# A change to a kernel

A Trainium2 kernel in Tile for eight cores. Each change is traced through the code before it is run; then its result is given, and at the end why.

## The inputs

From the reference program:

~~~python
kernel_name = 'mk_seq_preln_d1_jaxref_r4_4c3b13'
_drawn_inputs = setup_float32
def setup_float32(seed: int=0):
    np.random.seed(seed)
    _w = jnp.asarray
    def _L0_attn_setup():
        import jax, jax.numpy as jnp
        import numpy as np
        B, L, D = (8, 1024, 256)
        EPS = 1e-05
        key = jax.random.key(0)
        ks = jax.random.split(key, 8)
        s = 0.02
        return {'x': jax.random.normal(ks[0], (B, L, D), dtype=jnp.float32), 'decay': jnp.full((D,), 0.9, dtype=jnp.float32), 'Wr': jax.random.normal(ks[1], (D, D), dtype=jnp.float32) * s, 'br': jnp.zeros((D,), dtype=jnp.float32), 'Wg': jax.random.normal(ks[2], (D, D), dtype=jnp.float32) * s, 'bg': jnp.zeros((D,), dtype=jnp.float32), 'Wo': jax.random.normal(ks[3], (D, D), dtype=jnp.float32) * s, 'bo': jnp.zeros((D,), dtype=jnp.float32), 'ln_w': jnp.ones((D,), dtype=jnp.float32), 'ln_b': jnp.zeros((D,), dtype=jnp.float32)}
    _L0_attn_in = _L0_attn_setup()
    def _L0_ffn_setup():
        import jax, jax.numpy as jnp
        import numpy as np
        NUM_HEADS = 16
        TOP_K = 2
        key = jax.random.key(0)
        ks = jax.random.split(key, 5)
        B, S, D, E = (4, 512, 256, 8)
        scale = 0.02
        return {'x': jax.random.normal(ks[0], (B, S, D), dtype=jnp.float32), 'W_qkv': jax.random.normal(ks[1], (D, 3 * D), dtype=jnp.float32) * scale, 'b_qkv': jnp.zeros((3 * D,), dtype=jnp.float32), 'W_gate': jax.random.normal(ks[2], (D, E), dtype=jnp.float32) * scale, 'b_gate': jnp.zeros((E,), dtype=jnp.float32), 'W_experts': jax.random.normal(ks[3], (E, D, D), dtype=jnp.float32) * scale, 'b_experts': jnp.zeros((E, D), dtype=jnp.float32)}
    _L0_ffn_in = _L0_ffn_setup()
    _d = {'L0_attn_x': _L0_attn_in['x'], 'L0_attn_decay': _L0_attn_in['decay'], 'L0_attn_Wr': _L0_attn_in['Wr'], 'L0_attn_br': _L0_attn_in['br'], 'L0_attn_Wg': _L0_attn_in['Wg'], 'L0_attn_bg': _L0_attn_in['bg'], 'L0_attn_Wo': _L0_attn_in['Wo'], 'L0_attn_bo': _L0_attn_in['bo'], 'L0_attn_ln_w': _L0_attn_in['ln_w'], 'L0_attn_ln_b': _L0_attn_in['ln_b'], 'L0_ffn_W_qkv': _L0_ffn_in['W_qkv'], 'L0_ffn_b_qkv': _L0_ffn_in['b_qkv'], 'L0_ffn_W_gate': _L0_ffn_in['W_gate'], 'L0_ffn_b_gate': _L0_ffn_in['b_gate'], 'L0_ffn_W_experts': _L0_ffn_in['W_experts'], 'L0_ffn_b_experts': _L0_ffn_in['b_experts']}
    _x0 = _d['L0_attn_x']
    _d['L0_attn_x'] = jax.random.normal(jax.random.fold_in(jax.random.key(0), 1), (4, 2048, 256), dtype=_x0.dtype)
    del _x0
    return _d
def setup_float32(seed=0):
    import zlib
    import numpy as np
    out = dict(_drawn_inputs(seed))
    spreads = {'L0_attn_decay': (0.8999999761581421, 0.2),
     'L0_attn_br': (0.0, 0.1),
     'L0_attn_bg': (0.0, 0.447),
     'L0_attn_bo': (0.0, 0.1),
     'L0_attn_ln_w': (1.0, 0.2),
     'L0_attn_ln_b': (0.0, 0.1),
     'L0_ffn_b_qkv': (0.0, 0.1),
     'L0_ffn_b_gate': (0.0, 0.1),
     'L0_ffn_b_experts': (0.0, 0.349)}
    factors = {}
    for name, (base, spread) in spreads.items():
        noise = np.random.default_rng([zlib.crc32(name.encode()), seed]).standard_normal(out[name].shape)
        drawn = base * np.exp(spread * noise) if base else spread * noise
        out[name] = jnp.asarray(drawn.astype(out[name].dtype))
    for name, factor in factors.items():
        out[name] = (out[name] * factor).astype(out[name].dtype)
    return out
def setup_inputs():
    return {k: jnp.asarray(v).astype(jnp.bfloat16) for k, v in setup_float32(0).items()}
~~~

## The kernel

This version passes the check below. Parts that the changes do not touch are left out, as marked.

~~~python
from collections import deque
from contextlib import ExitStack
import numpy as np
from concourse import bass, mybir
BF = mybir.dt.bfloat16
F32 = mybir.dt.float32
ACT = mybir.ActivationFunctionType
OP = mybir.AluOpType
AX = mybir.AxisListType
ENG = mybir.EngineType
NC = 8
NB = 4
L = 2048
D = 256
TOK = L // NC
W = 64
T = TOK + W
H = 16
HD = 16
VW = 17
E = 8
EPS = 1e-5
NFLAG = 12
TIGHT = 2.0 ** -5
WIDE = 15.0
ITERS = 3
STEP = 3
SLOT = 1340
HOLD = -1
def input_shard_spec():
    return {}
def kernel(tc, ins, outs):
# ... lines 33 to 46 left out
    with ExitStack() as st:
        wp = st.enter_context(tc.sbuf_pool(name="work", bufs=2))
# ... lines 49 to 54 left out
        def big_psum(shape, dtype):
            n = 1
            for k in shape[1:]:
                n *= k
            t = scp.tile([128, 1536 if dtype == F32 else 3072], dtype, name="sc")
            a = t[:, 0:n]
            if len(shape) == 3:
                a = a.rearrange("p (a b) -> p a b", a=shape[1])
            return a
        def small_psum(shape, dtype):
            return mp.tile(shape, dtype, name="m")[:]
        identf = cp.tile([128, 128], F32, name="identf")
        ident = cp.tile([128, 128], BF, name="ident")
        g.memset(identf[:], 0.0)
        g.affine_select(out=identf[:], in_=identf[:], compare_op=OP.not_equal, fill=1.0, base=0, pattern=[[-1, 128]], channel_multiplier=1)
        nhalf = cp.tile([128, 3], F32, name="nhalf")
        v.memset(nhalf[:], -0.5)
        ones = cp.tile([1, 128], BF, name="ones")
        v.memset(ones[:], 1.0)
        v.tensor_copy(ident[:], identf[:])
        zeros = cp.tile([128, VW], BF, name="zeros")
        v.memset(zeros[:], 0.0)
        def load_x(b):
            xt = cp.tile([128, 2, D], BF, name="xt%d" % b)
            nc.sync.dma_start(out=xt[:], in_=x[b, bass.ds(pid * TOK, TOK), :].rearrange("(t p) d -> p t d", p=128))
            xw = cp.tile([W, D], BF, name="xw%d" % b)
            nc.sync.dma_start(out=xw[:], in_=x[b, bass.ds((pid * TOK + (L - W)) % L, W), :])
            return xt, xw
        def row(ap):
            return ap.rearrange("(o n) -> o n", o=1)
        wg = cp.tile([128, 2, D], BF, name="wg")
        wr = cp.tile([128, 2, D], BF, name="wr")
        wo = cp.tile([128, 2, D], BF, name="wo")
        def load_sq(t, n):
            nc.scalar.dma_start(out=t[:], in_=ins["L0_attn_" + n][:, :].rearrange("(c p) d -> p c d", p=128))
        cols = cp.tile([128, 5, 2], BF, name="cols")
        def load_col(e, i, n):
            e.dma_start(out=cols[:, i, :], in_=ins["L0_attn_" + n][:].rearrange("(c p) -> p c", p=128))
# ... lines 93 to 98 left out
        rmask = cp.tile([128, 1], F32, name="rmask")
# ... lines 100 to 102 left out
        eo = cp.tile([128, 2], F32, name="eo")
        nc.gpsimd.dma_start(out=eo[:], in_=eo_d[:, :])
        load_sq(wo, "Wo")
        wqkv = cp.tile([128, 2, 768], BF, name="wqkv")
        nc.sync.dma_start(out=wqkv[:], in_=ins["L0_ffn_W_qkv"][:, :].rearrange("(c p) n -> p c n", p=128))
        rows = cp.tile([1, 4, D], BF, name="rows")
# ... lines 109 to 111 left out
        wgate = cp.tile([128, 2, E], BF, name="wgate")
        nc.sync.dma_start(out=wgate[:], in_=ins["L0_ffn_W_gate"][:, :].rearrange("(c p) e -> p c e", p=128))
        bgate = cp.tile([1, E], BF, name="bgate")
        nc.sync.dma_start(out=bgate[:], in_=row(ins["L0_ffn_b_gate"][:]))
        bexp = cp.tile([E + 1, D], BF, name="bexp")
        nc.sync.dma_start(out=bexp[0:E, :], in_=ins["L0_ffn_b_experts"][:, :])
        nc.sync.dma_start(out=bexp[E:E + 1, :], in_=row(ins["L0_ffn_b_qkv"][2 * D:3 * D]))
        cTs = [cp.tile([E + 1, TOK], BF, name="cT%d" % i) for i in range(2)]
        wexp = cp.tile([128, 2, E, D], BF, name="wexp")
# ... lines 121 to 123 left out
        marks = cp.tile([128, NC, 2], F32, name="marks")
        g.memset(marks[:], 1.0)
        good = cp.tile([1, 1], mybir.dt.int32, name="good")
        avt = avp.tile([128, 2 * TOK], F32, name="avt")
        colf = cp.tile([128, 5, 2], F32, name="colf")
        br = colf[:, 2]
        bgh = cp.tile([128, 2], F32, name="bgh")
        th0 = cp.tile([128, 2], F32, name="th0")
        df = cp.tile([128, 2], F32, name="df")
        om2 = cp.tile([128, 2], F32, name="om2")
        om2m = cp.tile([128, 2], F32, name="om2m")
        dfb = cp.tile([128, 2, T], F32, name="dfb")
        qkbf = cp.tile([128, 4], F32, name="qkbf")
        qkbe = cp.tile([128, 2, 2], F32, name="qkbe")
        wgT = cp.tile([128, 2, D], BF, name="wgT")
        wrT = cp.tile([128, 2, D], BF, name="wrT")
        woT = cp.tile([128, 2, D], BF, name="woT")
        wot1 = cp.tile([128, 2, D], BF, name="wot1")
        woc = cp.tile([128, 2, D], BF, name="woc")
        crow = cp.tile([128, D], F32, name="crow")
        meanm = cp.tile([128, 128], BF, name="meanm")
        lnbb = cp.tile([128, 2, 128], BF, name="lnbb")
        wqk = cp.tile([128, 2, 4, 128], BF, name="wqk")
        bqk = cp.tile([1, 4, 128], BF, name="bqk")
        def transpose_weight(src, dst, scale=1.0):
            ps = big_psum([128, 2, D], BF)
            for c in range(2):
                for k in range(2):
                    pe.transpose(ps[:, c, k * 128:(k + 1) * 128], src[:, k, c * 128:(c + 1) * 128], ident[:])
            s.activation(dst[:], ps, ACT.Copy, scale=scale)
        def setup_decay():
            v.tensor_copy(colf[:, 0:3], cols[:, 0:3])
            s.activation(th0[:], colf[:, 0], ACT.Tanh, scale=0.5)
            v.tensor_scalar(bgh[:], colf[:, 1], 0.5, None, OP.mult)
            v.tensor_scalar(om2[:], th0[:], -0.25, 0.25, OP.mult, OP.add)
            v.tensor_scalar(om2m[:], om2[:], rmask[:], None, OP.mult)
            v.tensor_scalar(df[:], th0[:], 0.5, 0.5, OP.mult, OP.add)
            for c in range(2):
                g.tensor_copy(dfb[:, c, :], df[:, c:c + 1].to_broadcast([128, T]))
        def setup_wo():
            transpose_weight(wo, woT)
            g.tensor_copy(colf[:, 3:5], cols[:, 3:5])
            g.memset(meanm[:], 1.0 / D)
            for c in range(2):
                s.activation(wot1[:, c, :], woT[:, c, :], ACT.Copy, scale=colf[:, 3, c:c + 1])
                g.tensor_copy(lnbb[:, c, :], cols[:, 4, c:c + 1].to_broadcast([128, 128]))
            yield
            ps = small_psum([128, 2, D], F32)
            for c in range(2):
                pe.matmul(ps[:, 0, 0:D], lhsT=meanm[:], rhs=wot1[:, c, :], start=(c == 0), stop=(c == 1))
            for c in range(2):
                pe.matmul(ps[:, 1, 0:D], lhsT=lnbb[:, c, :], rhs=woT[:, c, :], start=(c == 0), stop=False)
            pe.matmul(ps[:, 1, 0:D], lhsT=ones[:], rhs=rows[:, 0, :], start=False, stop=True)
            s.activation(crow[:], ps[:, 1, 0:D], ACT.Copy)
            for c in range(2):
                v.tensor_tensor(woc[:, c, :], wot1[:, c, :], ps[:, 0, 0:D], OP.subtract)
                yield
        def setup_qk():
# ... lines 182 to 189 left out
            for a in range(4):
                pe.matmul(ps[:, a:a + 1], lhsT=bqk[:, a, :], rhs=ones[:, 0:1], start=True, stop=True)
            s.activation(qkbf[:], ps, ACT.Copy)
            for e in range(2):
                g.tensor_scalar(qkbe[:, e, :], qkbf[:, 0:2], eo[:, e:e + 1], None, OP.mult)
# ... lines 195 to 198 left out
        def spin(n):
            if "to" not in warm:
                warm["to"] = small_psum([128, 512], F32)
            for _ in range(n):
                pe.matmul(warm["to"], lhsT=ident[:], rhs=wg[:].rearrange("p a b -> p (a b)"), start=True, stop=True)
        def rsqrt(var, n):
            a = wp.tile([128, n], F32, name="rsa%d" % n)
            v.tensor_scalar(a[:], var, EPS, None, OP.add)
            r = wp.tile([128, n], F32, name="rsr%d" % n)
            g.tensor_tensor(r[:], a[:], nhalf[:, 0:n], OP.pow)
            return r
        def layer1(b, S):
            first = b == 0
            psum = big_psum if first else small_psum
            def pair(shape):
                if first:
                    return [psum(shape, F32) for _ in range(2)]
                t = psum([128, 2, shape[1]], F32)
                return [t[:, 0, :], t[:, 1, :], t]
            xt, xw = xs[b]
            stt = wp.tile([128, 3, 6], F32, name="st1")
            mv = wp.tile([128, 3, 2], F32, name="mv1")
            g.memset(mv[:], 1.0)
            for i in range(2):
                v.bn_stats(stt[:, i, :], xt[:, i, :])
            v.bn_stats(stt[0:W, 2, :], xw[:])
            for i in range(2):
                v.bn_aggr(mv[:, i, :], stt[:, i, :])
            v.bn_aggr(mv[0:W, 2, :], stt[0:W, 2, :])
            rstd = rsqrt(mv[:, :, 1], 3)
            yield 0, 1600, 900, 1
            xn = wp.tile([128, 3, D], BF, name="xn1")
            for i in (0, 1, 2):
                n = 128 if i < 2 else W
                src = xt[:, i, :] if i < 2 else xw[:]
                v.tensor_scalar(xn[0:n, i, :], src, mv[0:n, i, 0:1], rstd[0:n, i:i + 1], OP.subtract, OP.mult)
            yield 0, 500
            xT = wp.tile([128, 2, T], BF, name="xT1")
            ps = psum([128, 2, T], BF)
            for c in range(2):
                cs = slice(c * 128, (c + 1) * 128)
                for i in range(2):
                    pe.transpose(ps[:, c, W + i * 128:W + (i + 1) * 128], xn[:, i, cs], ident[:])
                pe.transpose(ps[:, c, 0:W], xn[0:W, 2, cs], ident[0:W, 0:W])
            for c in range(2):
                if first and c == 1:
                    s.activation(xT[:, c, :], ps[:, c, :], ACT.Copy)
                else:
                    v.tensor_copy(xT[:, c, :], ps[:, c, :])
            yield 300, 500
            a = wp.tile([128, 2, T], F32, name="a")
            th = wp.tile([128, 2, T], F32, name="th")
            u = wp.tile([128, 2, T], F32, name="u")
            hs = [wp.tile([128, 2, T + 1], BF, name="h%d" % i) for i in range(2)]
            for h in hs:
                g.memset(h[:, :, 0:1], 0.0)
            for c in range(2):
                cs = slice(c * 128, (c + 1) * 128)
                zp = psum([128, T], F32)
                for k in range(2):
                    pe.matmul(zp, lhsT=wgT[:, k, cs], rhs=xT[:, k, :], start=(k == 0), stop=(k == 1))
                if not first:
                    zs = wp.tile([128, T], F32, name="zs%d" % c)
                    v.tensor_copy(zs[:], zp)
                    zp = zs[:]
                    yield 270, 400, SLOT + 500, 1
                s.activation(th[:, c, :], zp, ACT.Tanh, bias=bgh[:, c:c + 1], scale=0.5)
                v.tensor_scalar(a[:, c, 0:W], th[:, c, 0:W], om2m[:, c:c + 1], om2m[:, c:c + 1], OP.mult, OP.add)
                if first:
                    s.activation(a[:, c, W:T], th[:, c, W:T], ACT.Identity, bias=om2[:, c:c + 1], scale=om2[:, c:c + 1])
                else:
                    v.tensor_scalar(a[:, c, W:T], th[:, c, W:T], om2[:, c:c + 1], om2[:, c:c + 1], OP.mult, OP.add)
                v.scalar_tensor_tensor(u[:, c, :], xT[:, c, :], br[:, c:c + 1], a[:, c, :], OP.subtract, OP.mult)
                yield 0, 900, 300, c
            for c in range(2):
                v.tensor_tensor_scan(hs[0][:, c, 1:T + 1], dfb[:, c, :], u[:, c, :], 0.0, OP.mult, OP.add)
            yield 0, 1450, 0
            cur = hs[0]
            for it in range(ITERS):
                new = hs[(it + 1) % 2]
                if it == ITERS - 1:
                    xc = wp.tile([128, 2, D], F32, name="xc")
                    g.tensor_tensor(xc[:], xt[:], crow[:, None, :].to_broadcast([128, 2, D]), OP.add)
                if first:
                    pts = [psum([128, T], F32) for _ in range(2)]
                    for k in range(2):
                        for c, pt in enumerate(pts):
                            if k == 0:
                                pe.matmul(pt, lhsT=ident[:], rhs=xT[:, c, :], start=True, stop=False)
                            pe.matmul(pt, lhsT=wrT[:, k, c * 128:(c + 1) * 128], rhs=cur[:, k, 0:T], start=False, stop=(k == 1))
                for c in range(2):
                    cs = slice(c * 128, (c + 1) * 128)
                    if first:
                        pt = pts[c]
                    else:
                        pt = psum([128, T], F32)
                        pe.matmul(pt, lhsT=ident[:], rhs=xT[:, c, :], start=True, stop=False)
                        for k in range(2):
                            pe.matmul(pt, lhsT=wrT[:, k, cs], rhs=cur[:, k, 0:T], start=False, stop=(k == 1))
                    v.scalar_tensor_tensor(u[:, c, :], pt, br[:, c:c + 1], a[:, c, :], OP.subtract, OP.mult)
                    if c == 0 and not first:
                        yield 400, 480
                for c in range(2):
                    v.tensor_tensor_scan(new[:, c, 1:T + 1], dfb[:, c, :], u[:, c, :], 0.0, OP.mult, OP.add)
                yield 400, 1950, 0, 0, 480
                cur = new
            if first:
                setup_qk()
            yp = psum([128, 2, D], BF)
            for i in range(2):
                for c in range(2):
                    pe.transpose(yp[:, i, c * 128:(c + 1) * 128], cur[:, c, W + 1 + i * 128:W + 1 + (i + 1) * 128], ident[:])
            sty = wp.tile([128, 2, 6], F32, name="sty")
            mvy = wp.tile([128, 2, 2], F32, name="mvy")
# ... lines 313 to 318 left out
            x1 = wp.tile([128, 2, D], F32, name="x1")
            st2 = wp.tile([128, 2, 6], F32, name="st2")
            mv2 = wp.tile([128, 2, 2], F32, name="mv2")
            ops = pair([128, D])
            for i, op in enumerate(ops[0:2]):
                for c in range(2):
                    pe.matmul(op, lhsT=cur[:, c, W + 1 + i * 128:W + 1 + (i + 1) * 128], rhs=woc[:, c, :], start=(c == 0), stop=(c == 1))
            for i, op in enumerate(ops[0:2]):
                v.scalar_tensor_tensor(x1[:, i, :], op, rstdy[:, i:i + 1], xc[:, i, :], OP.mult, OP.add)
            for i in range(2):
                v.bn_stats(st2[:, i, :], x1[:, i, :])
            for i in range(2):
                v.bn_aggr(mv2[:, i, :], st2[:, i, :])
            rstd2 = rsqrt(mv2[:, :, 1], 2)
            yield 520, 1800, 800, 1, 830
            xn2 = wp.tile([128, 2, D], BF, name="xn2")
            for i in range(2):
                v.tensor_scalar(xn2[:, i, :], x1[:, i, :], mv2[:, i, 0:1], rstd2[:, i:i + 1], OP.subtract, OP.mult)
            yield 0, 450
            tp = psum([128, 2, TOK], BF)
            for c in range(2):
                for i in range(2):
                    pe.transpose(tp[:, c, i * 128:(i + 1) * 128], xn2[:, i, c * 128:(c + 1) * 128], ident[:])
            xT2 = wp.tile([128, 2, TOK], BF, name="xT2")
            for c in range(2):
                if first and c == 1:
                    s.activation(xT2[:, c, :], tp[:, c, :], ACT.Copy)
                else:
                    v.tensor_copy(xT2[:, c, :], tp[:, c, :])
            yield 220, 450
            vpay = wp.tile([128, 2 * H * VW], BF, name="vpay")
            v3 = vpay[:, 0:2 * H * VW].rearrange("p (a h w) -> p a h w", a=2, h=H)
            g.memset(v3[:, :, :, HD:HD + 1], 1.0)
            kpay = wp.tile([128, 2, TOK], BF, name="kpay")
            kps = pair([128, TOK])
            for gr, kp in enumerate(kps[0:2]):
                for c in range(2):
                    pe.matmul(kp, lhsT=wqk[:, c, 2 + gr, :], rhs=xT2[:, c, :], start=(c == 0), stop=(c == 1))
            for gr, kp in enumerate(kps[0:2]):
                if not first:
                    if gr == 0:
                        v.tensor_tensor(kpay[:], kps[2], qkbf[:, 2:4, None].to_broadcast([128, 2, TOK]), OP.add)
                elif gr == 1:
                    s.activation(kpay[:, gr, :], kp, ACT.Identity, bias=qkbf[:, 2 + gr:3 + gr])
                else:
                    v.tensor_scalar(kpay[:, gr, :], kp, qkbf[:, 2 + gr:3 + gr], None, OP.add)
            if not first:
                yield 520, 620
            kall = kvp.tile([128, NC, 2, TOK], BF, name="kall")
            vall = kvp.tile([128, NC, 2 * H * VW], BF, name="vall")
            def values():
                vps = pair([128, D])
                for i, vp in enumerate(vps[0:2]):
                    for c in range(2):
                        pe.matmul(vp, lhsT=xT2[:, c, i * 128:(i + 1) * 128], rhs=wqkv[:, c, 2 * D:3 * D], start=(c == 0), stop=(c == 1))
                for i, vp in enumerate(vps[0:2]):
                    if not first:
                        if i == 0:
                            v.tensor_copy(v3[:, :, :, 0:HD], vps[2].rearrange("p i (h w) -> p i h w", h=H))
                    elif i == 1:
                        s.activation(v3[:, i, :, 0:HD], vp.rearrange("p (h w) -> p h w", h=H), ACT.Copy)
                    else:
                        v.tensor_copy(v3[:, i, :, 0:HD], vp.rearrange("p (h w) -> p h w", h=H))
            if not first:
                values()
            with tc.collective(replica_groups=group, shared_outs=[kall[:], vall[:]], sems=2) as cc:
                ksem, vsem = cc.sems
                cc.remote_dma_broadcast_einops(kall[:].rearrange("p r a b -> p r (a b)"), kpay[:].rearrange("p a b -> p (a b)"), remote_sem=ksem, repeat="R p f -> S p R f")
                if first:
                    values()
                cc.remote_dma_broadcast_einops(vall[:], vpay[:], remote_sem=vsem, repeat="R p f -> S p R f")
# ... lines 390 to 392 left out
            q2 = kvp.tile([128, 2, 2, TOK], BF, name="q2")
            qps = pair([128, TOK])
            for gr, qp in enumerate(qps[0:2]):
                for c in range(2):
                    pe.matmul(qp, lhsT=wqk[:, c, gr, :], rhs=xT2[:, c, :], start=(c == 0), stop=(c == 1))
            for gr, qp in enumerate(qps[0:2]):
                for e in range(2):
                    if not first:
                        if gr == 0:
                            v.scalar_tensor_tensor(q2[:, e], qps[2], eo[:, e:e + 1], qkbe[:, e, :, None].to_broadcast([128, 2, TOK]), OP.mult, OP.add)
                    elif e == 1:
                        s.activation(q2[:, e, gr, :], qp, ACT.Identity, bias=qkbe[:, 1, gr:gr + 1], scale=eo[:, 1:2])
                    else:
                        v.tensor_scalar(q2[:, e, gr, :], qp, qkbf[:, gr:gr + 1], eo[:, e:e + 1], OP.add, OP.mult)
            S.update(x1=x1, xT2=xT2, kall=kall, vall=vall, q2=q2, kpay=kpay, h=cur, hp=hs[(ITERS + 1) % 2])
            yield 520, 1250
        def moe(b, S):
            xT2, x1 = S["xT2"], S["x1"]
            gp = small_psum([128, 2, E], F32)
            for i in range(2):
                for c in range(2):
                    pe.matmul(gp[:, i, :], lhsT=xT2[:, c, i * 128:(i + 1) * 128], rhs=wgate[:, c, :], start=(c == 0), stop=False)
                pe.matmul(gp[:, i, :], lhsT=ones[:], rhs=bgate[:], start=False, stop=True)
            lg = wp.tile([128, 2, E], F32, name="lg")
            v.tensor_copy(lg[:], gp)
            top = wp.tile([128, 2, 8], F32, name="top")
            for i in range(2):
                v.max(top[:, i, :], lg[:, i, :])
            ex = wp.tile([128, 2, E], F32, name="ex")
            v.tensor_tensor(ex[:], lg[:], top[:, :, 0:1].to_broadcast([128, 2, E]), OP.subtract)
            msk = wp.tile([128, 2, E], F32, name="msk")
            v.tensor_tensor(msk[:], lg[:], top[:, :, 1:2].to_broadcast([128, 2, E]), OP.is_ge)
            yield 60, 650, 1400, 1, 100
            s.activation(ex[:], ex[:], ACT.Exp)
            sm = wp.tile([128, 2], F32, name="sm")
            v.tensor_reduce(sm[:], ex[:], AX.X, OP.add)
            v.tensor_tensor(ex[:], ex[:], msk[:], OP.mult)
            v.reciprocal(sm[:], sm[:])
            cf = wp.tile([128, 2, E], F32, name="cf")
            v.tensor_tensor(cf[:], ex[:], sm[:, :, None].to_broadcast([128, 2, E]), OP.mult)
            cb = wp.tile([128, 2, E], BF, name="cb")
            v.tensor_copy(cb[:], cf[:])
            yield 0, 750, 500
            tp = small_psum([E, 2, 128], BF)
            for i in range(2):
                pe.transpose(tp[:, i, :], cb[:, i, :], ident[:])
            cT = cTs[b % 2]
            v.tensor_copy(cT[0:E, :].rearrange("e (a b) -> e a b", a=2), tp)
            yield 110, 220
            mps = small_psum([128, 2, D], F32)
# ... lines 443 to 445 left out
            base = wp.tile([128, 2, D], F32, name="base")
            v.tensor_tensor(base[:], mps, x1[:], OP.add)
            S["base"] = base
            yield 214, 620
            for e in range(0, E, 2):
                for i in range(2):
                    mps = small_psum([128, 2 * D], F32)
                    for c in range(2):
                        pe.matmul(mps, lhsT=xT2[:, c, i * 128:(i + 1) * 128], rhs=wexp[:, c, e:e + 2, :].rearrange("p e d -> p (e d)"), start=(c == 0), stop=(c == 1))
                    for k in range(2):
                        v.scalar_tensor_tensor(base[:, i, :], mps[:, k * D:(k + 1) * D], cf[:, i, e + k:e + k + 1], base[:, i, :], OP.mult, OP.add)
                    yield 520, 950, -900
            S["moe"] = True
        def quad_out(S, q):
            avs = wp.tile([128, TOK], BF, name="avs")
            v.tensor_copy(avs[:], avt[:, (q % 2) * TOK:(q % 2 + 1) * TOK])
            yield 0, 350
            tp = small_psum([128, 2, 128], BF)
            for i in range(2):
                pe.transpose(tp[:, i, :], avs[:, i * 128:(i + 1) * 128], ident[:])
            tv = tp.rearrange("p i (j w) -> p i j w", j=4)
            rec = wp.tile([128, 2, 4, 1], F32, name="rec")
            v.reciprocal(rec[:], tv[:, :, :, HD:HD + 1])
            on = wp.tile([128, 2, 4 * HD], F32, name="on%d" % q)
# ... lines 470 to 475 left out
            part = t[:, :, lo:lo + 64]
            v.tensor_tensor(part, on[:], S["base"][:, :, q * 64:(q + 1) * 64], OP.add)
            S["done"] = S.get("done", 0) + 1
            yield 0, 220
        def flags(b, S):
            yield 0, 1, 10 * SLOT, 1
            f = S["flags"] = wp.tile([128, NFLAG], BF, name="flags")
# ... lines 483 to 485 left out
            dh = wp.tile([128, 2, T], BF, name="dh")
            g.tensor_tensor(dh[:], h[:, :, 1:T + 1], hp[:, :, 1:T + 1], OP.subtract)
            yield 0, 1, 3000, 1
            v.tensor_reduce(f[:, 4:6], dh[:], AX.X, OP.max, apply_absolute_value=True)
# ... lines 490 to 497 left out
            fall = wp.tile([128, NC, NFLAG], BF, name="fall")
# ... lines 499 to 506 left out
            if b == NB - 1:
                sb = wp.tile([128, 2 * NC], BF, name="marksb")
# ... lines 509 to 511 left out
                low = wp.tile([1, 1], F32, name="low")
                v.tensor_reduce(low[:], col, AX.X, OP.add)
                v.tensor_scalar(good[:], low[:], 32.0, None, OP.mult)
                yield 60, 300, 0
        def judge(fl):
            lim = wp.tile([128, NC, 2], F32, name="lim")
            v.tensor_scalar(lim[:], fl[:, :, 6:8], TIGHT, 1e-30, OP.mult, OP.add)
            ok = wp.tile([128, NC, 2], F32, name="ok")
            v.tensor_tensor(ok[:], fl[:, :, 4:6], lim[:], OP.is_le)
            v.tensor_tensor(marks[:], marks[:], ok[:], OP.mult)
            yield
            jump = wp.tile([128, 2, NC - 1, 2], F32, name="jump")
            v.tensor_tensor(jump[:, 0], fl[:, 0:NC - 1, 0:2], fl[:, 1:NC, 2:4], OP.subtract)
            v.tensor_tensor(jump[:, 1], fl[:, 1:NC, 2:4], fl[:, 0:NC - 1, 0:2], OP.subtract)
            for k in range(2):
                v.tensor_tensor(ok[:, 0:NC - 1], jump[:, k], lim[:, 0:NC - 1], OP.is_le)
                v.tensor_tensor(marks[:, 0:NC - 1], marks[:, 0:NC - 1], ok[:, 0:NC - 1], OP.mult)
            yield
            big = wp.tile([128, NC // 2, 4], F32, name="big")
# ... lines 531 to 537 left out
        def gather(b, src, lo, hi):
            n = hi - lo
            oall = wp.tile([128, NC, 2 * n], BF, name="oall%d" % n)
            with tc.collective(replica_groups=group, shared_outs=[oall[:]], sems=1) as cc:
                (recv,) = cc.sems
                cc.remote_dma_broadcast_einops(oall[:], src[:].rearrange("p i d -> p (i d)"), remote_sem=recv, repeat="R p f -> S p R f")
                cc.wait_inc(recv, 16, acquire=[oall[:]])
            nc.sync.dma_start(out=out[b, :, lo:hi].rearrange("(r i p) d -> p (r i) d", i=2, p=128), in_=oall[:].rearrange("p r (i d) -> p (r i) d", i=2))
        def finish(b, S):
            for n, t in S["ob"]:
                while S.get("done", 0) < n:
                    yield 0, 0, 0, 1
                gather(b, t, D * n // 4 - t.shape[2], D * n // 4)
            yield 0, 0, 0, 1
        states = [dict() for _ in range(NB)]
        l1 = layer1(0, states[0])
        next(l1)
        setup_decay()
        transpose_weight(wg, wgT)
        for _ in range(4):
            next(l1)
        transpose_weight(wr, wrT, -1.0)
        for _ in range(2):
            next(l1)
        swo = setup_wo()
        next(swo)
        next(l1)
        next(swo)
        next(l1)
        next(swo)
        for _ in l1:
            pass
        spin(4)
        steps = []
        for b in range(NB):
            for q in range(4):
                tiles = [(r, j) for r in range(NC) for j in range(4)]
                for t0 in range(0, len(tiles), STEP):
                    steps.append((b, q, tiles[t0:t0 + STEP]))
        scs, prs = {}, {}
        def qk(n, busy=0):
            b, q, part = steps[n]
            gr, e = divmod(q, 2)
            S = states[b]
            sc = scs[n] = scp.tile([128, STEP, 512], F32, name="sc")
            for _ in range(busy):
                pe.matmul(sc[:, 0, :], lhsT=ident[:], rhs=wqkv[:, 0, 0:512], start=True, stop=True)
            for i in range(2):
                for k, (r, j) in enumerate(part):
                    js = slice(32 * j, 32 * j + 32)
                    pe.matmul(sc[:, k, i * TOK:(i + 1) * TOK], lhsT=S["kall"][js, r, gr, i * 128:(i + 1) * 128], rhs=S["q2"][js, e, gr, :], start=(i == 0), stop=(i == 1), tile_position=(32 * j, 0), skip_group_check=True)
        def exp(n):
            m = len(steps[n][2])
            pr = prs[n] = pp.tile([128, STEP, 512], BF, name="pr")
            s.activation(pr[:, 0:m, :], scs.pop(n)[:, 0:m, :], ACT.Exp, scale=0.25)
        def av(n, busy=0):
            b, q, part = steps[n]
            pr = prs.pop(n)
            for i in range(2):
                for _ in range(i * busy):
                    j = part[0][1]
                    pe.matmul(avt[32 * j:32 * j + VW, (q % 2) * TOK:(q % 2 + 1) * TOK], lhsT=zeros[:], rhs=wqkv[:, 0, 0:TOK], start=False, stop=False, tile_position=(0, 32 * j), skip_group_check=True)
                for k, (r, j) in enumerate(part):
                    h = q * 4 + j
                    vv = states[b]["vall"][:, r, (i * H + h) * VW:(i * H + h + 1) * VW]
                    pe.matmul(avt[32 * j:32 * j + VW, (q % 2) * TOK:(q % 2 + 1) * TOK], lhsT=vv, rhs=pr[:, k, i * TOK:(i + 1) * TOK], start=(r == 0 and i == 0), stop=(r == NC - 1 and i == 1), tile_position=(0, 32 * j), skip_group_check=True)
        class Work:
            def __init__(self, gen, light=False):
                self.gen, self.ready, self.light = gen, 0, light
        urgent, l1q, moeq, lowq = [], [], [], []
        plan = {"dve": 0, "bank": 0, "held": None}
        def advance(qu, w, now):
            try:
                y = next(w.gen)
            except StopIteration:
                qu.remove(w)
                return 0
            cost, dve, lat, w.light, evac = y + (0, 0, y[1])[len(y) - 2:]
            if cost == HOLD:
                plan["held"] = w
                plan["more"] = 1
                w.ready = now + SLOT + 1
                return dve
            if plan["held"] is w:
                plan["held"], plan["bank"] = None, now + 600
                plan["more"] = 2
            start = max(plan["dve"], now + cost + 100)
            if dve:
                plan["dve"] = start + dve
            w.ready = start + dve + lat if dve else now + 1
            if cost:
                plan["bank"] = start + evac
            return cost
        def background(now):
            spent = 0
            for qu, n in ((urgent, 9), (l1q, 1), (moeq, 1), (lowq, 1)):
                for w in qu[0:n]:
                    while w in qu and w.ready <= now:
                        if not w.light and plan["held"] is not w and (spent or plan["held"] or plan["bank"] > now + 40):
                            break
                        spent += advance(qu, w, now)
            return spent
        spent = 300
        turn, done_av = False, 0
        qk(0)
        qk(1)
        spin(3)
        for n, (b, q, part) in enumerate(steps):
            if n == 0 or steps[n - 1][0] != b:
                if b + 1 < NB:
                    states[b]["ob"] = [(4, wp.tile([128, 2, D], BF, name="ob"))]
                else:
                    states[b]["ob"] = [(3, wp.tile([128, 2, 192], BF, name="ob3")), (4, wp.tile([128, 2, 64], BF, name="ob1"))]
# ... lines 651 to 660 left out
            if n + 2 < len(steps):
                qk(n + 2, 2 if pause else 0)
                if n == 0:
                    spin(4)
                    warm.clear()
            turn = False
            most = n if n + 1 == len(steps) else n - 1
            fill = plan.pop("more", 0) + (2 if spent < 200 or n < 8 else 1 if spent < 400 else 0)
            while not pause and not turn and done_av <= most and (done_av < most + 2):
                k = done_av
# ... lines 671 to 676 left out
            spent = background(n * SLOT)
        now = len(steps) * SLOT
        while urgent or moeq or lowq:
            now += SLOT
            background(now)
    def safe():
        N = NB * L
        xf = x.rearrange("b l d -> (b l) d")
        of = out.rearrange("b l d -> (b l) d")
        x1d = nc.dram_tensor("x1_all", [N, D], F32)[:, :]
# ... lines 687 to 689 left out
        with ExitStack() as st:
# ... lines 691 to 694 left out
            hT = kp.tile([128, 2, N], BF, name="s_hT")
            heads = kp.tile([128, 8], F32, name="s_heads")
            nc.sync.dma_start(out=heads[:], in_=head_d[:, :])
            ones5 = kp.tile([1, 512], BF, name="s_ones")
            v.memset(ones5[:], 1.0)
            def norm(src, dst, rstd_only=False):
                stt = sp.tile([128, 6], F32, name="s_st")
                mv = sp.tile([128, 2], F32, name="s_mv")
                v.bn_stats(stt[:], src)
                v.bn_aggr(mv[:], stt[:])
                r = sp.tile([128, 1], F32, name="s_r")
                v.tensor_scalar(mv[:, 1:2], mv[:, 1:2], EPS, None, OP.add)
                g.tensor_tensor(r[:], mv[:, 1:2], nhalf[:, 0:1], OP.pow)
                if dst is not None:
                    v.tensor_scalar(dst, src, mv[:, 0:1], r[:], OP.subtract, OP.mult)
                return r
            def flip(src, dst):
                tp = ps.tile([128, 2, 128], BF, name="s_tp")
                for c in range(2):
                    pe.transpose(tp[:, c, :], src[:, c * 128:(c + 1) * 128], ident[:])
                v.tensor_copy(dst, tp[:])
            with tc.sbuf_pool(name="s_rec", bufs=1) as rp:
                xT = rp.tile([128, 2, N], BF, name="s_xT")
                a = rp.tile([128, 2, N], F32, name="s_a")
                with tc.For_i(0, N, 128) as i:
                    xt = sp.tile([128, D], BF, name="s_x")
                    nc.sync.dma_start(out=xt[:], in_=xf[bass.ds(i, 128), :])
                    xn = sp.tile([128, D], BF, name="s_xn")
                    norm(xt[:], xn[:])
                    flip(xn, xT[:, :, bass.ds(i, 128)])
                with tc.For_i(0, N, 512) as i:
                    for c in range(2):
                        zp = ps.tile([128, 512], F32, name="s_mm")
                        for k in range(2):
                            pe.matmul(zp[:], lhsT=wgT[:, k, c * 128:(c + 1) * 128], rhs=xT[:, k, bass.ds(i, 512)], start=(k == 0), stop=(k == 1))
                        th = sp.tile([128, 512], F32, name="s_th")
                        s.activation(th[:], zp[:], ACT.Tanh, bias=bgh[:, c:c + 1], scale=0.5)
                        v.tensor_scalar(a[:, c, bass.ds(i, 512)], th[:], om2[:, c:c + 1], om2[:, c:c + 1], OP.mult, OP.add)
                hf = rp.tile([128, 2, NB], F32, name="s_hf")
                hb = rp.tile([128, 2, NB], BF, name="s_hb")
                u = rp.tile([128, 2, NB], F32, name="s_u")
                v.memset(hf[:], 0.0)
                v.memset(hb[:], 0.0)
                xv, av, hv = (t[:].rearrange("p c (b l) -> p c b l", b=NB) for t in (xT, a, hT))
                with tc.For_i(0, L, 8) as t0:
                    for t in range(8):
                        now = bass.ds(t0 + t, 1)
                        for c in range(2):
                            p = ps.tile([128, NB], F32, name="s_p%d" % c)
                            pe.matmul(p[:], lhsT=ident[:], rhs=xv[:, c, :, now].rearrange("p b o -> p (b o)"), start=True, stop=False)
                            for k in range(2):
                                pe.matmul(p[:], lhsT=wrT[:, k, c * 128:(c + 1) * 128], rhs=hb[:, k, :], start=False, stop=(k == 1))
                            v.scalar_tensor_tensor(u[:, c, :], p[:], br[:, c:c + 1], av[:, c, :, now].rearrange("p b o -> p (b o)"), OP.subtract, OP.mult)
                            v.scalar_tensor_tensor(hf[:, c, :], hf[:, c, :], df[:, c:c + 1], u[:, c, :], OP.mult, OP.add)
                        v.tensor_copy(hb[:], hf[:])
                        for c in range(2):
                            v.tensor_copy(hv[:, c, :, now].rearrange("p b o -> p (b o)"), hf[:, c, :])
            with tc.For_i(0, N, 128) as i:
                y = sp.tile([128, 2, 128], BF, name="s_y")
                v.tensor_copy(y[:], hT[:, :, bass.ds(i, 128)])
                yt = ps.tile([128, 2, 128], BF, name="s_tp")
# ... lines 756 to 758 left out
                op = ps.tile([128, 512], F32, name="s_mm")
                for c in range(2):
                    pe.matmul(op[:, 0:D], lhsT=y[:, c, :], rhs=woc[:, c, :], start=(c == 0), stop=(c == 1))
                xt = sp.tile([128, D], BF, name="s_x")
                nc.sync.dma_start(out=xt[:], in_=xf[bass.ds(i, 128), :])
                x1 = sp.tile([128, D], F32, name="s_x1")
# ... lines 765 to 767 left out
                xn = sp.tile([128, D], BF, name="s_xn")
                norm(x1[:], xn[:])
                flip(xn, hT[:, :, bass.ds(i, 128)])
            kT = kp.tile([128, 2, L], BF, name="s_kT")
            vt = kp.tile([128, 16, D], BF, name="s_v")
            bq = rows[:, 1:4, :].rearrange("o a n -> o (a n)")
            for b in range(NB):
                for gr in range(2):
                    for n in range(0, L, 512):
                        p = ps.tile([128, 512], F32, name="s_mm")
# ... lines 778 to 781 left out
                for t in range(16):
                    p = ps.tile([128, 512], F32, name="s_mm")
# ... lines 784 to 787 left out
                with tc.For_i(b * L, (b + 1) * L, 128) as i:
                    xc = sp.tile([128, 2, 128], BF, name="s_xc")
                    v.tensor_copy(xc[:], hT[:, :, bass.ds(i, 128)])
                    acc = sp.tile([128, D], F32, name="s_x1")
                    nc.sync.dma_start(out=acc[:], in_=x1d[bass.ds(i, 128), :])
                    p = ps.tile([128, 512], F32, name="s_mm")
# ... lines 794 to 796 left out
                    lg, ex, top, sm = (sp.tile([128, k], F32, name="s_g%d" % j) for j, k in enumerate((E, E, 8, 1)))
# ... lines 798 to 805 left out
                    cb = sp.tile([128, E], BF, name="s_cb")
                    v.tensor_copy(cb[:], ex[:])
                    tp = ps.tile([128, 2, 128], BF, name="s_tp")
                    pe.transpose(tp[0:E, 0, :], cb[:], ident[:])
                    ct = sp.tile([E, 128], BF, name="s_ct")
                    v.tensor_copy(ct[:], tp[0:E, 0, :])
                    p = ps.tile([128, 512], F32, name="s_mm")
                    pe.matmul(p[:, 0:D], lhsT=ct[:], rhs=bexp[0:E, :], start=True, stop=True)
                    v.tensor_tensor(acc[:], acc[:], p[:, 0:D], OP.add)
                    for e in range(E):
                        p = ps.tile([128, 512], F32, name="s_mm")
# ... lines 817 to 819 left out
                    qT = sp.tile([128, 2, 128], F32, name="s_qT")
                    for gr in range(2):
                        p = ps.tile([128, 512], F32, name="s_mm")
# ... lines 823 to 826 left out
                    on = sp.tile([128, D], BF, name="s_on")
                    for h in range(H):
                        qm = sp.tile([128, 128], BF, name="s_qm")
                        v.tensor_scalar(qm[:], qT[:, h // 8, :], heads[:, h % 8:h % 8 + 1], None, OP.mult)
                        pr = sp.tile([128, L], BF, name="s_pr")
                        part = sp.tile([128, 2], F32, name="s_part")
                        sc = [ps2.tile([128, L // 2], F32, name="s_sc%d" % k) for k in range(2)]
# ... lines 834 to 837 left out
                        m = sp.tile([128, 1], F32, name="s_m")
# ... lines 839 to 842 left out
                        rs = sp.tile([128, 1], F32, name="s_rs")
                        v.tensor_reduce(rs[:], pr[:], AX.X, OP.add)
                        v.reciprocal(rs[:], rs[:])
                        ov = ps.tile([128, 512], F32, name="s_mm")
                        for t in range(16):
                            tp = ps.tile([128, 2, 128], BF, name="s_tp")
                            pe.transpose(tp[:, 0, :], pr[:, t * 128:(t + 1) * 128], ident[:])
                            pt = sp.tile([128, 128], BF, name="s_pt")
# ... lines 851 to 859 left out
~~~

## The check

Each version is built for the chip and then run in the instruction-level simulator with its race detector on. The run must end, and the outputs must be finite and agree with the reference within bounds. A version can fail by a data race, a semaphore race, a deadlock, NaN or inf, wrong values, a read of memory that it has not written, or a refusal by the build. The simulator fills memory that was never written with NaN and refuses most reads of bytes that still belong to an earlier tile. Tile gives a tile its slot at its first write; tiles of one tag take their slots in the order in which the code first writes them, while other ready work may be reordered; a deadlock over slots is found when the kernel is built.

## Change 1, to the kernel above

~~~diff
--- before.py
+++ after.py
@@ -234,22 +234,31 @@
                 v.tensor_scalar(xn[0:n, i, :], src, mv[0:n, i, 0:1], rstd[0:n, i:i + 1], OP.subtract, OP.mult)
             yield 0, 500
             xT = wp.tile([128, 2, T], BF, name="xT1")
-            ps = psum([128, 2, T], BF)
+            if first:
+                pts = [psum([128, T], BF) for _ in range(2)]
+            else:
+                ps = psum([128, 2, T], BF)
+                pts = [ps[:, 0, :], ps[:, 1, :]]
             for c in range(2):
                 cs = slice(c * 128, (c + 1) * 128)
                 for i in range(2):
-                    pe.transpose(ps[:, c, W + i * 128:W + (i + 1) * 128], xn[:, i, cs], ident[:])
-                pe.transpose(ps[:, c, 0:W], xn[0:W, 2, cs], ident[0:W, 0:W])
+                    pe.transpose(pts[c][:, W + i * 128:W + (i + 1) * 128], xn[:, i, cs], ident[:])
+                pe.transpose(pts[c][:, 0:W], xn[0:W, 2, cs], ident[0:W, 0:W])
             for c in range(2):
                 if first and c == 1:
-                    s.activation(xT[:, c, :], ps[:, c, :], ACT.Copy)
+                    s.activation(xT[:, c, :], pts[c], ACT.Copy)
                 else:
-                    v.tensor_copy(xT[:, c, :], ps[:, c, :])
+                    v.tensor_copy(xT[:, c, :], pts[c])
             yield 300, 500
             a = wp.tile([128, 2, T], F32, name="a")
             th = wp.tile([128, 2, T], F32, name="th")
             u = wp.tile([128, 2, T], F32, name="u")
             hs = [wp.tile([128, 2, T + 1], BF, name="h%d" % i) for i in range(2)]
+            if first:
+                w0 = wp.tile([128, 2, T], F32, name="w0")
+                for c in range(2):
+                    v.tensor_scalar(w0[:, c, 0:W], xT[:, c, 0:W], br[:, c:c + 1], om2m[:, c:c + 1], OP.subtract, OP.mult)
+                    v.tensor_scalar(w0[:, c, W:T], xT[:, c, W:T], br[:, c:c + 1], om2[:, c:c + 1], OP.subtract, OP.mult)
             for h in hs:
                 g.memset(h[:, :, 0:1], 0.0)
             for c in range(2):
@@ -263,13 +272,18 @@
                     zp = zs[:]
                     yield 270, 400, SLOT + 500, 1
                 s.activation(th[:, c, :], zp, ACT.Tanh, bias=bgh[:, c:c + 1], scale=0.5)
+                if first:
+                    v.scalar_tensor_tensor(u[:, c, :], th[:, c, :], 1.0, w0[:, c, :], OP.add, OP.mult)
+                    continue
                 v.tensor_scalar(a[:, c, 0:W], th[:, c, 0:W], om2m[:, c:c + 1], om2m[:, c:c + 1], OP.mult, OP.add)
-                if first:
-                    s.activation(a[:, c, W:T], th[:, c, W:T], ACT.Identity, bias=om2[:, c:c + 1], scale=om2[:, c:c + 1])
-                else:
-                    v.tensor_scalar(a[:, c, W:T], th[:, c, W:T], om2[:, c:c + 1], om2[:, c:c + 1], OP.mult, OP.add)
+                v.tensor_scalar(a[:, c, W:T], th[:, c, W:T], om2[:, c:c + 1], om2[:, c:c + 1], OP.mult, OP.add)
                 v.scalar_tensor_tensor(u[:, c, :], xT[:, c, :], br[:, c:c + 1], a[:, c, :], OP.subtract, OP.mult)
                 yield 0, 900, 300, c
+            if first:
+                yield
+                for c in range(2):
+                    s.activation(a[:, c, 0:W], th[:, c, 0:W], ACT.Identity, bias=om2m[:, c:c + 1], scale=om2m[:, c:c + 1])
+                    s.activation(a[:, c, W:T], th[:, c, W:T], ACT.Identity, bias=om2[:, c:c + 1], scale=om2[:, c:c + 1])
             for c in range(2):
                 v.tensor_tensor_scan(hs[0][:, c, 1:T + 1], dfb[:, c, :], u[:, c, :], 0.0, OP.mult, OP.add)
             yield 0, 1450, 0
@@ -335,16 +349,20 @@
             for i in range(2):
                 v.tensor_scalar(xn2[:, i, :], x1[:, i, :], mv2[:, i, 0:1], rstd2[:, i:i + 1], OP.subtract, OP.mult)
             yield 0, 450
-            tp = psum([128, 2, TOK], BF)
+            if first:
+                tps = [psum([128, TOK], BF) for _ in range(2)]
+            else:
+                tp = psum([128, 2, TOK], BF)
+                tps = [tp[:, 0, :], tp[:, 1, :]]
             for c in range(2):
                 for i in range(2):
-                    pe.transpose(tp[:, c, i * 128:(i + 1) * 128], xn2[:, i, c * 128:(c + 1) * 128], ident[:])
+                    pe.transpose(tps[c][:, i * 128:(i + 1) * 128], xn2[:, i, c * 128:(c + 1) * 128], ident[:])
             xT2 = wp.tile([128, 2, TOK], BF, name="xT2")
             for c in range(2):
                 if first and c == 1:
-                    s.activation(xT2[:, c, :], tp[:, c, :], ACT.Copy)
+                    s.activation(xT2[:, c, :], tps[c], ACT.Copy)
                 else:
-                    v.tensor_copy(xT2[:, c, :], tp[:, c, :])
+                    v.tensor_copy(xT2[:, c, :], tps[c])
             yield 220, 450
             vpay = wp.tile([128, 2 * H * VW], BF, name="vpay")
             v3 = vpay[:, 0:2 * H * VW].rearrange("p (a h w) -> p a h w", a=2, h=H)
@@ -557,8 +575,7 @@
         for _ in range(4):
             next(l1)
         transpose_weight(wr, wrT, -1.0)
-        for _ in range(2):
-            next(l1)
+        next(l1)
         swo = setup_wo()
         next(swo)
         next(l1)
@@ -624,7 +641,7 @@
             start = max(plan["dve"], now + cost + 100)
             if dve:
                 plan["dve"] = start + dve
-            w.ready = start + dve + lat if dve else now + 1
+            w.ready = start + dve + 120 + lat if dve else now + 1
             if cost:
                 plan["bank"] = start + evac
             return cost
~~~

### Trace

1. The diff, in order.
   - Hunk 1, xT: for batch 0 the single PSUM view `ps` becomes two `sc` tiles `pts`, each [128, 320] bf16. Other batches get two views of one `m` tile.
   - Hunk 1, w0: new work tile `w0`, F32 [128, 2, 320], batch 0 only, four `v.tensor_scalar` writes.
   - Hunk 2: batch 0 forms `u` from `th` and `w0`, then `continue`. A bare `yield` follows the loop, then four ScalarE writes of `a`.
   - Hunk 3: the transposes for `xT2` go into two `sc` tiles for batch 0.
   - Hunk 4: the driver makes one `next(l1)` after the `wr` transpose instead of two.
   - Hunk 5: `w.ready` gains 120 when `dve` is non-zero.

2. Transposes into `pts`. For c=0, i=0 writes columns 64:192, i=1 writes 192:320, and the window writes 0:64. All 320 columns are written; c=1 fills the second tile likewise. `big_psum([128, T], BF)` slices 320 of 3072 elements and skips the three-axis rearrange, so `pts[c][:, lo:hi]` is two-dimensional. The output is 640 bytes, starting in the tile's first bank. Starts at bytes 0, 128 and 384 are 4-byte multiples and the runs are even, which satisfies the Trainium skill's PSUM page on 2-byte transposes. For later batches the `m` tile is still 1280 bytes, with the same addresses as before.

3. Can two live `sc` tiles starve the pool? The pool's `bufs` line is not printed. The kernel does hold two at once: `pair` makes two, both written before either is read, and the iteration loop does the same. Each `sc` tile is 6 KiB, three banks; two make six, and `avt` and `m` fit in the other two. The order here is write `pts[0]`, write `pts[1]`, read each, then `zp`. The preceding `transpose_weight(wg, wgT)` tile is read by its own activation earlier in the code. No third tile has to coexist, so no slot cycle arises. Separate tiles also put VectorE's and ScalarE's reads in different banks.

4. `tps` in hunk 3. Each tile receives columns 0:128 and 128:256, all of TOK, and is read once. The preceding `ops` tiles are read by VectorE before this point in the code, and `kps` follows the copies. Closed as in step 3.

5. Operands of `w0`. `xT` is written by the copies just above. `br` is `colf[:, 2]`, and `om2` and `om2m` come from `setup_decay()`, which the driver calls after the first `next(l1)`, before this part of the generator runs. Both pointer scalars are F32, as the Trainium skill's VectorE page requires of two in one instruction. Columns 0:64 and 64:320 cover the tile; both halves of c are written.

6. Is `u` the same value? Formerly a = om2·th + om2 and u = (xT − br)·a. Now w0 = (xT − br)·om2 and u = (th + 1)·w0, which is equal in algebra and held in F32. The window uses `om2m`, so `rmask` still acts on columns 0:64. `th` is written over all T columns by the Tanh before it is read.

7. `a` is now written after the bare `yield`. Does anything read it earlier? In batch 0 the `continue` skips the old `a` writes and the old `u` line. The first reader is `v.scalar_tensor_tensor(u[:, c, :], pt, ..., a[:, c, :], ...)` in iteration 0, which follows in the code. The four activations cover 0:W and W:T for both c. Each Identity takes F32 [128, 1] bias and scale, computing om2·th + om2, with `om2m` in place of `om2` in the window. Tile orders ScalarE's writes before VectorE's reads. The scan reads only `dfb` and `u`, and the later overwrite of `u` follows it on tracked dependencies.

8. The driver count. Batch 0's yields were: statistics 1, xn 2, xT 3, gate 4 and 5, scan 6, iterations 7, 8, 9. They are now: statistics 1, xn 2, xT 3, bare 4, scan 5, iterations 6, 7, 8.
   - First `next`: yield 1, then decay and `wgT`.
   - Four more: yields 2 to 5, ending after the scan.
   - `wrT` is transposed, then one `next` runs iteration 0, its first reader.
   - `next(swo)`, `next(l1)` runs iteration 1, and `next(swo)` writes `crow` and `woc` c=0.
   - `next(l1)` runs iteration 2, which reads `crow`. Then `next(swo)` writes `woc` c=1, before `ops` reads it.
   So `crow` is not read unwritten. With only one call removed against one yield removed, the alignment holds.

9. Does the bare `yield` break the planner? `advance` computes `y + (...)` and would fail on None. The bare yield sits under `if first:`, and batch 0's generator is driven only by `next` and by `for _ in l1: pass`. Later batches never meet it.

10. Leftover names. `ps` and `tp` are unset for batch 0, and no printed later line of `layer1` reads either from before. Lines 313 to 318 are left out.

11. Space. `w0` adds 2560 bytes in each of two slots, 5120 per partition. The total cannot be formed, as several pools' depths are left out.

12. The 120 in `w.ready`. Does the later readiness move `layer1(b + 1)` past the point where `qk` needs `kall`? A batch is 4 × 11 = 44 steps of 1340, and `qk(n + 2)` first needs the next batch at local step 42. Without contention, the delay is cost + 100 + dve + 120 + lat.
    - Statistics: 2720, three slots where 2600 took two.
    - `zs` yield: 2730, three instead of two, for each c.
    - Gate: 1420, two instead of one, for each c.
    - Scan 1670 stays two; each iteration stays one plus two.
    - `ops`: 3340 stays three. `kpay`: 1360, two instead of one.
    With about two slots for the hidden yields, the sum rises from near 29 to near 35. That is below 42, but `moe` and `quad_out` compete for `plan["bank"]`. Lines 651 to 660 are left out, so whether a boundary forces the rest is not shown. A miss would be a missing `kall` while building. Possible, not shown.

13. Can the changed emission order deadlock slots? In the printed work generators, each `m` tile is written and evacuated within one segment, so reordering segments does not nest them. Work tags have two slots: `x1` and `h` of batch b must have their last reader emitted before batch b+2 writes. `flags` delays 13400 + 3000, about thirteen slots; another 120 per yield adds at most a few. The margin looks ample, though the enqueue lines are left out.

14. Weighing. The data changes for batch 0 close: full coverage, equal algebra, writers ahead of readers. The riskiest new access is the read of `crow` in iteration 2, closed by replacing two `next(l1)` calls with one. The residual risk is the planner shift in step 12 and the unsummed 5 KiB. The forecast is a pass.

Verdict before the run: it passes the check (chance of passing: 86 in 100).

### Result

The version passed the check.

## Why change 1 passed

A near version read memory that it had not written, or went out of bounds:

~~~text
concourse.bass_interp.WorkerFailure: Worker process crashed during simulation: 1 (exit code 1), 2 (exit code 1), 3 (exit code 1), 4 (exit code 1), 5 (exit code 1), 6 (exit code 1), 7 (exit code 1), 8 (exit code 1)
Worker 1 raised RuntimeError: Attempt to read data for sbuf tensor wrT_200 (id: 45) accessed memory that's uninitialized
(The other workers' errors are in this exception's `raised`, and on stderr.)
~~~

From that version to this one:

~~~diff
--- before.py
+++ after.py
@@ -281,4 +281,5 @@
                 yield 0, 900, 300, c
             if first:
+                yield
                 for c in range(2):
                     s.activation(a[:, c, 0:W], th[:, c, 0:W], ACT.Identity, bias=om2m[:, c:c + 1], scale=om2m[:, c:c + 1])
@@ -575,4 +576,5 @@
             next(l1)
         transpose_weight(wr, wrT, -1.0)
+        next(l1)
         swo = setup_wo()
         next(swo)
~~~

The place where this could most easily have broken is the count of `next(l1)` calls against the yields of batch 0. The change drops the two per-c yields of the gate loop through `continue` and adds one bare `yield`, so one yield is lost; the driver drops one call.

Batch 0 then yields at statistics, xn, xT, the bare yield, the first scan and the three iterations. The first call and the four in the loop end after the first scan. `transpose_weight(wr, wrT, -1.0)` is emitted next, and the single following `next(l1)` emits iteration 0, whose matmul has `lhsT=wrT[:, k, c * 128:(c + 1) * 128]`.

The near version lacks both that bare `yield` and that `next(l1)`. Its first five calls reach yields 1 to 5 of a shorter list: statistics, xn, xT, first scan, iteration 0. Iteration 0 is thus emitted before `wrT` is written, and worker 1's error names `wrT_200` as uninitialized; all eight workers crashed, but the other seven errors are not printed. The deciding rule is from the code and the message: a tile's writer must be emitted before its reader, because Tile orders conflicting accesses to a tile by the order in which the code makes them.

On a chip. No chip run of this version is shown, and a pass in the simulator leaves that open.

The trace in hindsight. The forecast was right. Step 8 decided it: it counted the yields and placed `wrT` between the first scan and iteration 0, which is what the near version loses. It named `crow` as the read to guard; step 14 repeats that as "The riskiest new access is the read of `crow` in iteration 2", while the near run shows the nearest edge is `wrT` in iteration 0. Step 8 did mention `wrT` with "its first reader". Step 5 misstates a rule without harm: the VectorE page asks that two pointer scalars of one instruction share a dtype, not that they be F32. Steps 3, 10, 11, 12 and 13 rested partly on left-out lines; the pass settles their doubts for the check: the pool depths, lines 313 to 318, the space for `w0`, the planner shift and the slots.

To carry over. When a change adds or removes a yield in a generator that is stepped by counted `next` calls, recount which segment each call emits and check that every tile written between calls, here `wrT`, precedes its first reader.
